# Final combine: loading the two scattered expert results back from DRAM and adding them to the residual, split over two DMA-issuing engines

A Trainium2 kernel in raw Bass, reviewed for correctness before it was run.

## The reference

~~~python
import numpy as np
import jax
import jax.numpy as jnp
def _softmax(x, axis=-1):
    return jax.nn.softmax(x, axis=axis)
def _gelu(x):
    return jax.nn.gelu(x, approximate=True)
def _silu(x):
    return jax.nn.silu(x)
def _sigmoid(x):
    return jax.nn.sigmoid(x)
def _layernorm(x, axis=-1, eps=1e-05):
    m = jnp.mean(x, axis=axis, keepdims=True)
    v = jnp.var(x, axis=axis, keepdims=True)
    return (x - m) / jnp.sqrt(v + eps)
def _scatter_add(tgt, idx, src, axis=0):
    return tgt.at[idx].add(src)
def _segment_sum(src, seg, n):
    return jax.ops.segment_sum(src, seg, n)
kernel_name = 'mk_adj_ffn_d1_adj_r2_d3022d'
def setup_inputs(seed: int=0):
    np.random.seed(seed)
    _w = jnp.asarray
    def _rec_inputs():
        import jax
        import jax.numpy as jnp
        _gk = jax.random.key(seed)
        x = -0.0005207 + 1.001 * jax.random.normal(jax.random.fold_in(_gk, 1), (2048, 128), jnp.float32)
        _w = (1.0 + jnp.arange(2048, dtype=jnp.float32)) ** (-0.5)
        _w = _w / _w.mean()
        _pij = jnp.clip(0.00195312 * _w[:, None] * _w[None, :], 0.0, 1.0)
        _a = jax.random.uniform(jax.random.fold_in(_gk, 2), (2048, 2048)) < _pij
        adj = _a.astype(jnp.int32)
        return (x, adj)
    x, adj = _rec_inputs()
    def _L0_gnn_setup():
        import jax, jax.numpy as jnp
        import numpy as np
        N = 4096
        D_IN = 128
        D_OUT = 128
        NEG_INF = -9000000000000000.0
        key = jax.random.key(seed)
        k1, k2, k3, k4 = jax.random.split(key, 4)
        node_features = jax.random.normal(k1, (N, D_IN), dtype=jnp.float32)
        adjacency_matrix = jax.random.randint(k2, (N, N), 0, 2, dtype=jnp.int32)
        W = jax.random.normal(k3, (D_OUT, D_IN), dtype=jnp.float32) / np.sqrt(D_IN)
        b_W = jnp.zeros((D_OUT,), dtype=jnp.float32)
        a_vec = jax.random.normal(k4, (2 * D_OUT,), dtype=jnp.float32) / np.sqrt(2 * D_OUT)
        b_a = jnp.zeros((1,), dtype=jnp.float32)
        return {'node_features': node_features, 'adjacency_matrix': adjacency_matrix, 'W': W, 'b_W': b_W, 'a_vec': a_vec, 'b_a': b_a}
    _L0_gnn_all = _L0_gnn_setup()
    _L0_gnn_in = {k: v for k, v in _L0_gnn_all.items() if k in ('W', 'b_W', 'a_vec', 'b_a')}
    del _L0_gnn_all
    def _L0_ffn_setup():
        import jax, jax.numpy as jnp
        import numpy as np
        D_IN, D_HID, D_OUT = (128, 256, 128)
        N_EXPERTS, TOP_K = (64, 2)
        B, S = (8, 2048)
        key = jax.random.key(seed)
        ks = jax.random.split(key, 8)
        scale_in = 1.0 / np.sqrt(D_IN)
        scale_hid = 1.0 / np.sqrt(D_HID)
        return {'x': jax.random.normal(ks[0], (B, S, D_IN), dtype=jnp.float32), 'Wr': jax.random.uniform(ks[1], (D_IN, N_EXPERTS), jnp.float32, -scale_in, scale_in), 'br': jax.random.uniform(ks[2], (N_EXPERTS,), jnp.float32, -scale_in, scale_in), 'W1': jax.random.uniform(ks[3], (N_EXPERTS, D_IN, D_HID), jnp.float32, -scale_in, scale_in), 'b1': jax.random.uniform(ks[4], (N_EXPERTS, D_HID), jnp.float32, -scale_in, scale_in), 'W2': jax.random.uniform(ks[5], (N_EXPERTS, D_HID, D_OUT), jnp.float32, -scale_hid, scale_hid), 'b2': jax.random.uniform(ks[6], (N_EXPERTS, D_OUT), jnp.float32, -scale_hid, scale_hid)}
    _L0_ffn_all = _L0_ffn_setup()
    _L0_ffn_in = {k: v for k, v in _L0_ffn_all.items() if k in ('Wr', 'br', 'W1', 'b1', 'W2', 'b2')}
    del _L0_ffn_all
    return {'x': x, 'adj': adj, 'L0_gnn_W': _L0_gnn_in['W'], 'L0_gnn_b_W': _L0_gnn_in['b_W'], 'L0_gnn_a_vec': _L0_gnn_in['a_vec'], 'L0_gnn_b_a': _L0_gnn_in['b_a'], 'L0_ffn_Wr': _L0_ffn_in['Wr'], 'L0_ffn_br': _L0_ffn_in['br'], 'L0_ffn_W1': _L0_ffn_in['W1'], 'L0_ffn_b1': _L0_ffn_in['b1'], 'L0_ffn_W2': _L0_ffn_in['W2'], 'L0_ffn_b2': _L0_ffn_in['b2']}
def reference(x, adj, L0_gnn_W, L0_gnn_b_W, L0_gnn_a_vec, L0_gnn_b_a, L0_ffn_Wr, L0_ffn_br, L0_ffn_W1, L0_ffn_b1, L0_ffn_W2, L0_ffn_b2):
    import jax
    import jax.numpy as jnp
    def _L0_gnn_ref(node_features, adjacency_matrix, W, b_W, a_vec, b_a):
        import jax, jax.numpy as jnp
        import numpy as np
        N = 4096
        D_IN = 128
        D_OUT = 128
        NEG_INF = -9000000000000000.0
        h = node_features @ W.T + b_W
        a1, a2 = (a_vec[:D_OUT], a_vec[D_OUT:])
        e = (h @ a1)[:, None] + (h @ a2)[None, :] + b_a[0]
        e = jnp.where(e > 0, e, 0.2 * e)
        scores = jnp.where(adjacency_matrix > 0, e, jnp.float32(NEG_INF))
        attention = jax.nn.softmax(scores, axis=1)
        h_prime = attention @ h
        return h_prime
    def _L0_ffn_ref(x, Wr, br, W1, b1, W2, b2):
        import jax, jax.numpy as jnp
        import numpy as np
        D_IN, D_HID, D_OUT = (128, 256, 128)
        N_EXPERTS, TOP_K = (64, 2)
        B, S = (8, 2048)
        Bx, Sx, D = x.shape
        xf = x.reshape(-1, D)
        T = xf.shape[0]
        E = Wr.shape[1]
        logits = xf @ Wr + br
        topk_logits, topk_idx = jax.lax.top_k(logits, TOP_K)
        gates = jax.nn.softmax(topk_logits, axis=1)
        combine = jnp.zeros((T, E), xf.dtype).at[jnp.arange(T)[:, None], topk_idx].add(gates)
        out = jnp.zeros((T, W2.shape[-1]), xf.dtype)
        for e in range(E):
            h = jax.nn.relu(xf @ W1[e] + b1[e])
            y = h @ W2[e] + b2[e]
            out = out + combine[:, e:e + 1] * y
        return out.reshape(Bx, Sx, -1)
    x = x + _L0_gnn_ref(_layernorm(x, axis=-1), adj, L0_gnn_W, L0_gnn_b_W, L0_gnn_a_vec, L0_gnn_b_a)
    x = x + _L0_ffn_ref(_layernorm(x, axis=-1)[None], L0_ffn_Wr, L0_ffn_br, L0_ffn_W1, L0_ffn_b1, L0_ffn_W2, L0_ffn_b2)[0]
    return x
_drawn_inputs = setup_inputs
def setup_inputs(seed=0):
    import zlib
    import numpy as np
    out = dict(_drawn_inputs(seed))
    spreads = {'L0_gnn_b_W': (0.0, 0.1)}
    factors = {'L0_ffn_b1': 4.594}
    for name, (base, spread) in spreads.items():
        noise = np.random.default_rng([zlib.crc32(name.encode()), seed]).standard_normal(out[name].shape)
        drawn = base * np.exp(spread * noise) if base else spread * noise
        out[name] = jnp.asarray(drawn.astype(out[name].dtype))
    for name, factor in factors.items():
        out[name] = (out[name] * factor).astype(out[name].dtype)
    return out
~~~

## The kernel before

This version passed the check below.

Parts that the change does not touch are left out, as marked.

~~~python
from contextlib import ExitStack
import concourse.bass as bass
from concourse import mybir
def build(nc, x, adj, weights, biases, w1, b1, w2, b2, out):
    F32, BF16, I32, U32 = mybir.dt.float32, mybir.dt.bfloat16, mybir.dt.int32, mybir.dt.uint32
    ALU, ACT = mybir.AluOpType, mybir.ActivationFunctionType
    AX = mybir.AxisListType
    P = 128
    N, D = x.shape
    T = N // P
    E = b2.shape[0]
    HID = w2.shape[2] * P
    HB = HID // P
    TOPK = 2
    GRP = 4
    START = [0, 4, 8, 10, 12, 14, 15, T]
    NG = len(START) - 1
    SIZE = [START[q + 1] - START[q] for q in range(NG)]
    SLOT = [0, GRP, 0, 2, GRP, GRP + 2, GRP + 3]
    COUNTED = 2
    LAST = [START[q + 1] - 1 for q in range(NG)]
    PLACED = [(0, 0, 10), (0, 1, 10), (0, 2, 11), (0, 3, 11), (1, 4, 14), (1, 5, 15), (1, 6, 15), (1, 7, 15)]
    EARLY = 3
    NORMED = [(5 + 2 * i, 2 * i) for i in range(5)]
    LNS = [(t, t + 2) for t in range(0, T - 2, 2)] + [(T - 2, T - 1), (T - 1, T)]
    CB = 4
    ROW = D + 2
    ID_COL, GATE_COL = D, D + 1
    NB = TOPK * N // P + 1
    NG2 = (NB + 1) // 2
    STRIDE = N + 2
    DUMP = TOPK * N
    PAIRS = NB + E - 1
    UH, UY, UG = 4, 2, 8
    UW, RING, LATE = 4, 48, 4
    PACK = 4
    WORDS = -(-PAIRS // PACK)
    TAB = PACK * WORDS
    assert TOPK * E == P and TAB <= P and NB <= 64 and E <= 64
    EPS = 1e-5
    SLOPE = 0.2
    PENALTY = 2.0 ** 53
    HIGHEST = 3.0e38
    MAGIC = 1.5 * 2.0 ** 23
    ROUND = (P - 1) / (2.0 * P)
    AHEAD = 3
    ctx = ExitStack()
    with ctx:
        def sb(name, shape, dt=F32):
            return ctx.enter_context(nc.sbuf_tensor(name, shape, dt))
        def sem(name):
            return ctx.enter_context(nc.semaphore(name))
        table = nc.dram_tensor("table", (E * STRIDE + TOPK * P, ROW), I32, kind="Internal").ap()
        result = nc.dram_tensor("result", (DUMP + E + TOPK * P, D), F32, kind="Internal").ap()
        HEAD = 8
# ... lines 56 to 74 left out
        w1u = carve(UW * HID).rearrange("p (u h) -> p u h", u=UW)
        y_all = carve(NB * D).rearrange("p (b d) -> p b d", b=NB)
        xT_all = carve(NG2 * 2 * P)
        hT = carve(UH * HB * P).rearrange("p (u b i) -> p u b i", u=UH, b=HB)
# ... lines 79 to 81 left out
        w_later, w_here = (carve(NG2)[0:E, :] for _ in range(2))
        w_done = carve(NB)[0:E, :]
        in_block = carve(P)[0:E, :]
        gidx = carve(NG2).bitcast(I32)
        slot_id = carve(2 * NG2).bitcast(I32)
        slot_gate = carve(2 * NG2)
        rtab = carve(NB).bitcast(I32)[0:1, :]
        comb = carve(T * TOPK * E).rearrange("p (t k e) -> p t k e", t=T, k=TOPK)
        zl = xT_all[:, 0:TOPK * T * D].rearrange("p (k t d) -> p k t d", k=TOPK, t=T)
        xh, xhT = z_r[:, 1, :].rearrange("p (t d) -> p t d", t=T), pt_r[:, 1, :, :].rearrange("p t i -> p (t i)")
        s8 = sb("s8", [P, T])
# ... lines 93 to 104 left out
        iota_i = sb("iota_i", [P, P], I32)
        iota_e, iota_b = iota_p[:, 0:E], iota_p[:, 0:NB]
        ones_f = sb("ones_f", [E, P])
        before_f, upto_f, upto_h = (sb(f"{k}_f", [E + 1, E]) for k in ("before", "upto", "upto_half"))
        steps_i = sb("steps_i", [P, TAB + NB + NG2], I32)
        steps = sb("steps", [P, TAB + NB + NG2])
        pair_of, block_at, slot_at = steps[0:E, 0:TAB], steps[0:E, TAB:TAB + NB], steps[:, TAB + NB:TAB + NB + NG2]
        part = sb("part", [E, P])
        side = sb("side", [E + 1, P])
# ... lines 114 to 167 left out
        bank = [ctx.enter_context(nc.psum_tensor(f"bank{i}", [P, 512], F32)) for i in range(8)]
        OB, M0, M1 = bank[4:6], bank[6], bank[7]
        LB, RB = [M0] * (NG - 2) + [bank[0], bank[1]], [M1] * (NG - 1) + [bank[2]]
# ... lines 171 to 195 left out
        s_norm3 = sem("s_norm3")
        s_lift = sem("s_lift")
        s_lifted = sem("s_lifted")
        s_xT = sem("s_xT")
        s_xTs = sem("s_xTs")
        s_wa = sem("s_wa")
        s_was = sem("s_was")
        s_tr = sem("s_tr")
        s_trs = sem("s_trs")
        s_h = sem("s_h")
        s_hs = sem("s_hs")
        s_pen = sem("s_pen")
        s_z = sem("s_z")
        s_s8 = sem("s_s8")
        s_rv = sem("s_rv")
        s_lo = sem("s_lo")
        s_low = sem("s_low")
        s_lk = sem("s_lk")
        s_pt = sem("s_pt")
        s_ea = sem("s_ea")
        s_o = sem("s_o")
        s_ri = sem("s_ri")
        s_x1 = sem("s_x1")
        s_spread = sem("s_spread")
        s_ve2 = sem("s_ve2")
        s_rstd2 = sem("s_rstd2")
        s_row = sem("s_row")
        s_x2t = sem("s_x2t")
        s_x2s = sem("s_x2s")
        s_lgp = sem("s_lgp")
        s_lg = sem("s_lg")
        s_dve = sem("s_dve")
        s_gd = sem("s_gd")
        s_ge = sem("s_ge")
        s_gate = sem("s_gate")
        s_both = sem("s_both")
        s_cnt = sem("s_cnt")
        s_rk = sem("s_rk")
        s_pos = sem("s_pos")
        s_comb = sem("s_comb")
        s_pl = sem("s_pl")
        s_ct = sem("s_ct")
        s_cts = sem("s_cts")
        s_b2 = sem("s_b2")
        s_base = sem("s_base")
        s_tp = sem("s_tp")
        s_tab = sem("s_tab")
        s_edge = sem("s_edge")
        s_num = sem("s_num")
        s_mark = sem("s_mark")
        s_frac = sem("s_frac")
        s_where = sem("s_where")
        s_step = sem("s_step")
        s_b1 = sem("s_b1")
        s_above = sem("s_above")
        s_gidx = sem("s_gidx")
        s_mask = sem("s_mask")
        s_zero = sem("s_zero")
        s_tri = sem("s_tri")
        e_g = [sem(f"e_g{i}") for i in range(UG)]
        e_w = sem("e_w")
        e_xt = sem("e_xt")
        e_xts = sem("e_xts")
        e_h = sem("e_h")
        e_ha = sem("e_ha")
        e_hb = sem("e_hb")
        e_y = sem("e_y")
        e_acc = sem("e_acc")
        e_gated = sem("e_gated")
        e_put = sem("e_put")
        e_last = sem("e_last")
        d_z = [sem(f"d_z{i}") for i in range(6)]
        s_f1 = sem("s_f1")
        s_f2 = sem("s_f2")
        d_out = sem("d_out")
        s_nm2 = sem("s_nm2")
        block = ctx.enter_context(nc.Block())
        def hp(p, b):
            return bank[2 * (p % 2) + b][:, 0:P]
        def yp(p):
            return bank[4 + p % UY][:, 0:D]
        def xp(b):
            return bank[6 + b % 2][:, 0:2 * P]
        def kept(q):
            return slice(SLOT[q], SLOT[q] + SIZE[q])
        def low(t):
            return low_r[:, t % 2, :]
        def load_words(engine, name, k, i0, i1):
            regs = [engine.alloc_register(f"{name}{i}") for i in range(i0, i1)]
            engine.load(regs, words[0:1, k, i0:i1])
            return [engine.snap(r, min_val=0, max_val=64 ** PACK - 1) for r in regs]
        def field(regs, p, most):
            return nc.s_assert_within(regs[p // PACK] // 64 ** (p % PACK) % 64, 0, most,
                                      skip_runtime_bounds_check_because="the table's numbers are in range by construction")
        def block_of(regs, p):
            return field(regs, p, NB - 1)
        def slot_of(regs, p):
            return field(regs, p, RING - 1)
        @block.sync
        def _(sp):
            xt = x.rearrange("(p t) d -> p t d", p=P)
            for c in range(4):
                sp.dma_start(xs[:, 4 * c:4 * c + 4, :], xt[:, 4 * c:4 * c + 4, :]).then_inc(d_x[c], 16)
            for k in range(TOPK):
                sp.dma_start(b2_s[k * E:(k + 1) * E, :], b2).then_inc(d_bias, 16)
            sp.dma_start(b1_s[:, :], b1).then_inc(d_bias, 16)
            for t in range(8, T):
                sp.wait_ge(s_lk, t - 3)
                e0, ne = (t - 8) * (RING // 8), RING // 8
                sp.dma_start(w2s[:, e0:e0 + ne, :, :], w2[:, e0:e0 + ne, :, :]).then_inc(d_w2, 16)
            for c in range(RING // HEAD):
                if c == 1:
                    sp.wait_ge(s_z, T)
                if c == RING // HEAD - 1:
                    sp.wait_ge(s_lk, T - 1)
                e0 = c * HEAD
                sp.dma_start(w1s[:, e0:e0 + HEAD, :], w1[:, e0:e0 + HEAD, :]).then_inc(d_w1, 16)
            for c in range((E - RING) // LATE):
                e0, u0 = RING + c * LATE, c * LATE
                done = NB + u0 + LATE - 1
                sp.wait_ge(e_w, done)
                sp.dma_start(w1s[:, u0:u0 + LATE, :], w1[:, e0:e0 + LATE, :]).then_inc(d_late1[c], 16)
                sp.wait_ge(e_y, done)
                sp.dma_start(w2s[:, u0:u0 + LATE, :, :], w2[:, e0:e0 + LATE, :, :]).then_inc(d_late2[c], 16)
            sp.wait_ge(e_put, 16 * NB)
            zt = result[0:DUMP, :].rearrange("(k p t) d -> p k t d", k=TOPK, p=P)
            for c in range(2):
                sp.dma_start(zl[:, 0, 8 * c:8 * c + 8, :], zt[:, 0, 8 * c:8 * c + 8, :]).then_inc(d_z[c], 16)
            for c in range(4):
                sp.dma_start(zl[:, 1, 4 * c:4 * c + 4, :], zt[:, 1, 4 * c:4 * c + 4, :]).then_inc(d_z[2 + c], 16)
            ot = out.rearrange("(p t) d -> p t d", p=P)
            for c in range(4):
                sp.wait_ge(s_f2, c + 1)
                sp.dma_start(ot[:, 4 * c:4 * c + 4, :], xs[:, 4 * c:4 * c + 4, :]).then_inc(d_out, 16)
            sp.wait_ge(d_out, 64)
        @block.gpsimd
        def _(pool):
            def link(ins, n=[0]):
                n[0] += 1
                ins.then_inc(s_pl, 1)
                pool.wait_ge(s_pl, n[0])
            def load(t):
                if t >= 4:
                    pool.wait_ge(s_pen, t - 3)
                pool.dma_start(adj_r[:, t % 4, :], adj[t * P:(t + 1) * P, :]).then_inc(d_adj[t % 4], 16)
            pool.memset(expo[:, :], -0.5)
            link(pool.memset(ident[:, :], 0.0))
            pool.affine_select(out=ident[:, :], in_=ident[:, :], compare_op=ALU.not_equal, fill=1.0,
                               base=0, pattern=[[-1, P]], channel_multiplier=1).then_inc(s_const, 1)
            pool.memset(h[:, :, D + 1:D + 2], 1.0).then_inc(s_pool, 1)
            link(pool.memset(ones[:, :], 1.0))
            pool.affine_select(out=before[:, :], in_=ones[:, :], compare_op=ALU.is_gt, fill=0.0,
                               base=0, pattern=[[1, P]], channel_multiplier=-1).then_inc(s_pool, 1)
            pool.affine_select(out=upto[:, :], in_=ones[:, :], compare_op=ALU.is_ge, fill=0.0,
                               base=0, pattern=[[1, P]], channel_multiplier=-1).then_inc(s_pool, 1)
            pool.iota(iota_i[:, :], pattern=[[1, P]], base=0, channel_multiplier=0)
            pool.iota(ids[:, :, :], pattern=[[1, T], [N, TOPK]], base=0, channel_multiplier=T)
            link(pool.iota(pidx_i[:, :], pattern=[[1, 1]], base=0, channel_multiplier=1))
            pool.tensor_copy(iota_p[:, :], iota_i[:, :])
            pool.tensor_copy(pidx[:, :], pidx_i[:, :])
            pool.tensor_copy(rows_out[:, :, :, ID_COL], ids[:, :, :])
            pool.memset(cnt[:, 0, :], 0.0).then_inc(s_pool, 1)
            load(0)
            for c in range(4):
                pool.wait_ge(s_stat, c + 1)
                ct = slice(4 * c, 4 * c + 4)
                pool.tensor_tensor(rstd[:, ct], ve[:, ct], expo[:, ct], ALU.pow).then_inc(s_rstd, 1)
                pool.wait_ge(s_rstd, c + 1)
                pool.tensor_tensor(nm2[:, ct], nm2[:, ct], rstd[:, ct], ALU.mult).then_inc(s_nm, 1)
                if c == 0:
                    load(1)
            load(2)
            load(3)
            def rstd_of(i):
                t0, t1 = LNS[i]
                pool.wait_ge(s_spread, t1)
                pool.tensor_scalar(nm2[:, t0:t1], total[:, t0:t1], -1.0 / D, None, ALU.mult)
                pool.tensor_scalar(ve2[:, t0:t1], spread[:, t0:t1], 1.0 / D ** 3, EPS, ALU.mult, ALU.add).then_inc(s_ve2, 1)
                pool.wait_ge(s_ve2, i + 1)
                pool.tensor_tensor(rstd2[:, t0:t1], ve2[:, t0:t1], expo[:, t0:t1], ALU.pow).then_inc(s_rstd2, 1)
                pool.wait_ge(s_rstd2, i + 1)
                pool.tensor_tensor(nm2[:, t0:t1], nm2[:, t0:t1], rstd2[:, t0:t1], ALU.mult).then_inc(s_nm2, 1)
            def counts(q):
                pool.wait_ge(s_both, q + 1)
                b = both[:, kept(q), :]
                acc = cnt[:, q, :]
                for g in range(SIZE[q] - 1):
                    link(pool.tensor_tensor(cnt_t[:, g % 2, :], acc, b[:, g, :], ALU.add))
                    acc = cnt_t[:, g % 2, :]
                pool.tensor_tensor(cnt[:, q + 1, :], acc, b[:, SIZE[q] - 1, :], ALU.add).then_inc(s_cnt, 1)
            def place(q, t):
                pool.wait_ge(s_pos, q + 1)
                for k in range(TOPK):
                    pool.indirect_dma_start(table[:, :], bass.IndirectOffsetOnAxis(pos[:, t, k:k + 1], 0),
                                            rows_out[:, t, k, :].bitcast(I32), None).then_inc(d_put, 16)
            load(4)
            pool.tensor_copy(before_f[0:E, :], before[0:E, 0:E])
            pool.tensor_copy(upto_f[0:E, :], upto[0:E, 0:E])
            pool.tensor_scalar(upto_h[0:E, :], upto[0:E, 0:E], 0.5, None, ALU.mult)
            pool.tensor_scalar(part[:, :], iota_p[0:E, :], -1.0 / P, ROUND, ALU.mult, ALU.add)
            pool.tensor_scalar(first_row[:, :], pidx[0:E, :], float(STRIDE), -0.5, ALU.mult, ALU.add)
            pool.memset(turn_e[:, :], -1.0)
            pool.iota(steps_i[:, 0:TAB], pattern=[[1, TAB]], base=int(MAGIC), channel_multiplier=-1)
            pool.iota(steps_i[:, TAB:TAB + NB], pattern=[[1, NB]], base=int(MAGIC), channel_multiplier=0)
            link(pool.iota(steps_i[:, TAB + NB:TAB + NB + NG2], pattern=[[P, NG2]], base=0, channel_multiplier=1))
            pool.affine_select(out=turn_e[:, :], in_=turn_e[:, :], compare_op=ALU.not_equal, fill=RING - 1.0,
                               base=1 - RING, pattern=[[1, 1]], channel_multiplier=1)
# ... lines 403 to 440 left out
            pool.wait_ge(s_tab, 1)
            for b in range(NB):
                if b % (2 * UG) == 0 and b < 4 * UG:
                    pool.wait_ge(s_ids, b // (2 * UG) + 1)
                if b == NB - 1:
                    pool.wait_ge(e_last, 1)
                else:
# ... lines 448 to 451 left out
                    pool.wait_ge(e_gated, b + 1)
                pool.indirect_dma_start(result[:, :], bass.IndirectOffsetOnAxis(slot_id[:, b:b + 1], 0),
                                        y_all[:, b, :], None).then_inc(e_put, 16)
        @block.scalar
        def _(act):
# ... lines 457 to 539 left out
            def route_b(q):
                rows = slice(START[q], START[q + 1])
                act.wait_ge(s_gd, q + 1)
                act.activation(ge[:, rows], gd[:, rows], ACT.Exp).then_inc(s_ge, 1)
            for s in range(T):
                scores(s)
                if s == 1:
                    act.wait_ge(s_rows, 1)
                    act.dma_start(table[E * STRIDE:E * STRIDE + TOPK * P, :].rearrange("(p j) w -> p (j w)", j=TOPK),
                                  padrow[:, 1:1 + TOPK, :].rearrange("p j w -> p (j w)").bitcast(I32)).then_inc(d_tail, 16)
                if s >= 3:
                    deviation(s - 3)
                for at, t in NORMED:
                    if s == at:
                        norm(t)
                        norm(t + 1)
                if s == T - 1:
                    route_a(3)
                if s >= 1:
                    evac(s - 1)
                for q in range(EARLY):
                    if s == LAST[q] + 5:
                        route_b(q)
                if s == T - 2:
                    norm(T - 6)
                    norm(T - 5)
            deviation(T - 3)
            route_b(3)
            norm(T - 4)
            norm(T - 3)
            evac(T - 1)
            route_a(4)
            norm(T - 2)
            route_a(5)
            route_b(4)
            deviation(T - 1)
            route_b(5)
            norm(T - 1)
            route_a(6)
            route_b(6)
            for b0, b1_ in ((0, 16), (16, NB)):
                act.activation(y_all[:, b0:b1_, :],
                               ident[:, :].rearrange("p (b d) -> p b d", b=1).to_broadcast([P, b1_ - b0, D]), ACT.Copy, scale=0.0).then_inc(s_zero, 1)
            act.wait_ge(s_tp, 6)
            act.activation(b1p[:, :, :], b1_at.rearrange("p (b i) -> p b i", b=HB), ACT.Copy).then_inc(s_b1, 1)
            def x_evac(g):
                act.wait_ge(e_xt, g + 1)
                act.activation(xT_all[:, 2 * P * g:2 * P * g + 2 * P].rearrange("p (h j i) -> p h j i", h=2, j=2),
                               xp(g).rearrange("p (j h i) -> p h j i", h=2, j=2), ACT.Copy).then_inc(e_xts, 1)
            def relu(p):
                act.wait_ge(e_h, p + 1)
                act.activation(hT[:, p % UH, 0, :], hp(p, 0), ACT.Relu, bias=b1p[:, 0, p:p + 1]).then_inc(e_ha, 1)
            def fetch(p):
                if RING <= p < E and (p - RING) % LATE == 0:
                    act.wait_ge(d_late1[(p - RING) // LATE], 16)
                if p >= UW:
                    act.wait_ge(e_h, p - UW + 1)
                u = slot_of(slots, p)
                act.activation(w1u[:, p % UW, :], w1s[:, bass.ds(u, 1), :].rearrange("p e h -> p (e h)"), ACT.Copy).then_inc(e_w, 1)
            act.wait_ge(d_w1, 16 * (RING // HEAD))
            act.wait_ge(s_tab, 1)
            slots = load_words(act, "act_u", 1, 0, WORDS)
            for p in range(UW - 1):
                fetch(p)
            act.wait_ge(s_b1, 1)
            x_evac(0)
            x_evac(1)
            for p in range(PAIRS):
                relu(p)
                if p % 2 == 1 and p // 2 + 2 < NG2:
                    x_evac(p // 2 + 2)
                if p + UW - 1 < PAIRS:
                    fetch(p + UW - 1)
            for q in range(4):
                act.wait_ge(s_ct, q + 1)
                act.activation(combT[:, q * 512:q * 512 + 512], bank[q][:, :], ACT.Copy).then_inc(s_cts, 1)
        @block.vector
        def _(dve):
            chain = [0]
            def link(ins):
                chain[0] += 1
                ins.then_inc(s_dve, 1)
                dve.wait_ge(s_dve, chain[0])
            def stats(c):
                dve.wait_ge(d_x[c], 16)
                for t in range(4 * c, 4 * c + 4):
                    ins = dve.bn_stats(st[:, t, :], xs[:, t, :])
                link(ins)
                for t in range(4 * c, 4 * c + 4):
                    ins = dve.bn_aggr(mv[:, t, :], st[:, t, :])
                link(ins)
                dve.tensor_scalar(nm2[:, 4 * c:4 * c + 4], mv[:, 4 * c:4 * c + 4, 0], -1.0, None, ALU.mult)
                dve.tensor_scalar(ve[:, 4 * c:4 * c + 4], mv[:, 4 * c:4 * c + 4, 1], EPS, None, ALU.add).then_inc(s_stat, 1)
            def xT_evac(b):
                dve.wait_ge(s_xT, b + 1)
                dve.tensor_copy(xhT[:, 512 * b:512 * b + 512], bank[b][:, :]).then_inc(s_xTs, 1)
            dve.memset(ones_f[:, :], 1.0)
            dve.memset(wide[:, :], float(P))
            dve.memset(side[0:E, :], 1.0)
            dve.memset(side[E:E + 1, :], -float(P))
            for j in range(PACK):
                dve.memset(radix[0:E, j:j + 1], -(64.0 ** j))
                dve.memset(radix[E:E + 1, j:j + 1], 64.0 ** j)
            dve.memset(before_f[E:E + 1, :], 2.0 - P)
            dve.memset(upto_f[E:E + 1, :], 2.0 - P)
            dve.memset(upto_h[E:E + 1, :], 1.0 - P)
            dve.memset(edge[E:E + 1, :], 0.5 / P)
            dve.memset(half[:, :], 0.5)
            dve.memset(padrow[:, :, :], 0.0).then_inc(s_set, 1)
            dve.wait_ge(s_pool, 4)
            dve.wait_ge(s_set, 1)
            dve.tensor_scalar(sidx[0:P // 2, :], pidx[0:P // 2, :], 2.0, None, ALU.mult)
            dve.tensor_scalar(sidx[P // 2:P, :], pidx[P // 2:P, :], 2.0, 1.0 - P, ALU.mult, ALU.add)
            for into in (r_lo, r_hi, r_blk):
                dve.tensor_copy(into[E:E + 1, :], iota_p[E:E + 1, 0:TAB])
            for k in range(1 + TOPK):
                ins = dve.tensor_scalar(padrow[:, k, ID_COL:ID_COL + 1], pidx[:, :], float(DUMP + (E + (k - 1) * P if k else 0)), None, ALU.add)
            ins.then_inc(s_rows, 1)
            for c in range(4):
                stats(c)
            def penalty(t):
                dve.wait_ge(d_adj[t % 4], 16 * (t // 4 + 1))
                if t >= 2:
                    dve.wait_ge(s_z, t - 1)
                dve.tensor_scalar(pen[:, t % 2, :], adj_r[:, t % 4, :], 0, PENALTY, ALU.is_le, ALU.mult).then_inc(s_pen, 1)
            def scores(t):
                if t == 0:
                    dve.wait_ge(s_trs, 4)
                if t >= 3:
                    dve.wait_ge(s_pt, 4 * (t - 2))
                dve.wait_ge(s_pen, t + 1)
                dve.tensor_tensor_reduce(out=z_r[:, t % 3, :], in0=pen[:, t % 2, :], in1=trow[:, :], scale=1.0,
                                         scalar=HIGHEST, op0=ALU.add, op1=ALU.min, accum_out=tneg[:, t:t + 1]).then_inc(s_z, 1)
            def leaky(t):
                dve.wait_ge(s_low, t + 1)
                z = z_r[:, t % 3, :]
                dve.scalar_tensor_tensor(z, z, tneg[:, t:t + 1], low(t), ALU.subtract, ALU.min).then_inc(s_lk, 1)
            def residual(t):
                dve.wait_ge(s_o, t + 1)
                dve.reciprocal(rinv[:, t:t + 1], OB[t % 2][:, D + 1:D + 2]).then_inc(s_ri, 1)
                dve.wait_ge(s_ri, t + 1)
                if t == 0:
                    dve.wait_ge(s_lifted, 1)
                dve.scalar_tensor_tensor(xs[:, t, :], OB[t % 2][:, 0:D], rinv[:, t:t + 1], xs[:, t, :],
                                         ALU.mult, ALU.add, accum_out=total[:, t:t + 1]).then_inc(s_x1, 1)
            def top2(q):
                n = SIZE[q]
                dve.wait_ge(s_lgp, q + 1)
                for g in range(n):
                    ins = dve.max(top8[:, g, :], LB[q][:, E * g:E * g + E])
                link(ins)
                rows = slice(START[q], START[q + 1])
                dve.tensor_tensor(gd[:, rows], top8[:, 0:n, 1], top8[:, 0:n, 0], ALU.subtract).then_inc(s_gd, 1)
                for g in range(n):
# ... lines 694 to 703 left out
            def place(q):
                n = SIZE[q]
                rows = slice(START[q], START[q + 1])
                dve.wait_ge(s_ge, q + 1)
                link(dve.tensor_scalar(gs[:, rows], ge[:, rows], 1.0, None, ALU.add))
# ... lines 709 to 719 left out
            def base(q):
                dve.wait_ge(s_b2, q + 1)
                xq = xs[:, 4 * q:4 * q + 4, :].rearrange("p g d -> p (g d)")
                dve.tensor_tensor(xq, xq, bank[q][:, :], ALU.add).then_inc(s_base, 1)
            xT_evac(0)
            penalty(0)
# ... lines 726 to 771 left out
            dve.wait_ge(s_half, 1)
            dve.tensor_scalar(edge[0:E, :], halves[:, :], MAGIC, 2.0 / P, ALU.subtract, ALU.mult).then_inc(s_edge, 1)
            dve.tensor_scalar(c_e, halves[:, :], 2.0, -2.0 * MAGIC, ALU.mult, ALU.add)
            dve.tensor_scalar(side_e, halves[:, :], 2.0, P - 2.0 * MAGIC, ALU.mult, ALU.add)
            dve.tensor_scalar(w_e, halves[:, :], -1.0, MAGIC + STRIDE // 2, ALU.mult, ALU.add).then_inc(s_num, 1)
            dve.wait_ge(s_tp, 2)
            dve.tensor_scalar(mark[:, :], ends, MAGIC, None, ALU.add).then_inc(s_mark, 1)
            dve.wait_ge(s_mark, 1)
            dve.wait_ge(s_num, 1)
            dve.scalar_tensor_tensor(frac[:, :], last_g, MAGIC, ends[:, 2:3], ALU.subtract, ALU.subtract).then_inc(s_frac, 1)
            dve.tensor_scalar(w_later, block_at[:, 0:NG2], last_g, w_e, ALU.is_gt, ALU.mult)
            dve.tensor_scalar(w_here, block_at[:, 0:NG2], last_g, w_e, ALU.is_equal, ALU.mult)
            dve.tensor_scalar(w_done, block_at, last_e, None, ALU.is_ge)
            dve.wait_ge(s_frac, 1)
            dve.tensor_scalar(in_block, part[:, :], frac[:, :], None, ALU.is_le).then_inc(s_where, 1)
            dve.tensor_scalar(r_blk[0:E, :], pair_of, last_e, None, ALU.is_gt)
            dve.tensor_scalar(r_slot[:, :], pair_of, last_e, turn_e[:, :], ALU.is_gt, ALU.mult).then_inc(s_step, 1)
            dve.wait_ge(s_step, 1)
            dve.tensor_scalar(r_lo[0:E, :], pair_of, last_e, side_e, ALU.is_gt, ALU.mult)
            dve.tensor_scalar(r_hi[0:E, :], pair_of, first_e, c_e, ALU.is_ge, ALU.mult)
            dve.scalar_tensor_tensor(r_hot[:, :], pair_of, first_e, r_blk[0:E, :], ALU.is_ge, ALU.subtract).then_inc(s_step, 1)
            dve.wait_ge(s_tp, 3)
            dve.tensor_tensor(gidx, M1[:, 0:NG2], slot_at, ALU.add).then_inc(s_gidx, 1)
            dve.scalar_tensor_tensor(rtab, iota_b[0:1, :], 1.0, M1[0:1, P:P + NB], ALU.add, ALU.add)
            dve.wait_ge(s_tp, 4)
            dve.tensor_copy(words, coded.rearrange("p (k i) -> p k i", k=2)).then_inc(s_tab, 1)
            dve.wait_ge(s_tp, 5)
            lo, hi = (sides[:, k * P:k * P + TAB] for k in range(2))
            dve.tensor_scalar(above, lo, sidx[:, :], None, ALU.is_le).then_inc(s_above, 1)
            dve.wait_ge(s_above, 1)
            dve.scalar_tensor_tensor(mask, hi, sidx[:, :], above, ALU.is_gt, ALU.mult).then_inc(s_mask, 1)
            dve.wait_ge(s_mask, 1)
            def relu(p):
                dve.wait_ge(e_h, p + 1)
                dve.tensor_scalar(hT[:, p % UH, 1, :], hp(p, 1), b1p[:, 1, p:p + 1], 0.0, ALU.add, ALU.max).then_inc(e_hb, 1)
            def gather(p, b):
                dve.wait_ge(e_y, p + 1)
                if p:
                    dve.wait_ge(e_acc, p)
                y = y_all[:, bass.ds(b, 1), :].rearrange("p b d -> p (b d)")
                dve.scalar_tensor_tensor(y, yp(p), mask[:, p:p + 1], y, ALU.mult, ALU.add).then_inc(e_acc, 1)
            dve.wait_ge(s_zero, 2)
            dve.wait_ge(s_tab, 1)
            blocks = load_words(dve, "dve_b", 0, 0, WORDS)
            dve.wait_ge(s_b1, 1)
            relu(0)
            relu(1)
            for p in range(PAIRS):
                if p + 2 < PAIRS:
                    relu(p + 2)
                gather(p, block_of(blocks, p))
                if p < TOPK * T:
                    t, k = p // TOPK, p % TOPK
                    ins = dve.tensor_scalar(comb[:, t, k, :], iota_e, idxf[:, t, k:k + 1], gate[:, k, t:t + 1], ALU.is_equal, ALU.mult)
                    if p == TOPK * T - 1:
                        ins.then_inc(s_comb, 1)
                for n, (p0, g0, g1) in enumerate(((2 * UG, 0, UG), (NB, UG, NG2))):
                    if p == p0:
                        dve.wait_ge(e_xt, g1)
                    if p0 <= p < p0 + 4:
                        u, j = (p - p0) // 2, (p - p0) % 2
                        at, to = slice(u * P // 2, (u + 1) * P // 2), slice(j * P // 2, (j + 1) * P // 2)
                        dve.tensor_copy(slot_id[to, 2 * g0 + u:2 * g1:2], rows_in[at, g0:g1, j, ID_COL])
                        ins = dve.tensor_copy(slot_gate[to, 2 * g0 + u:2 * g1:2], rows_in[at, g0:g1, j, GATE_COL])
                        if p == p0 + 3:
                            ins.then_inc(s_ids, 1)
            dve.wait_ge(s_ids, 2)
            dve.wait_ge(e_acc, PAIRS)
            dve.tensor_scalar(y_all[:, NB - 1, :], y_all[:, NB - 1, :], slot_gate[:, NB - 1:NB], None, ALU.mult).then_inc(e_last, 1)
            for q in range(4):
                base(q)
            dve.wait_ge(s_base, 4)
            for c in range(2):
                dve.wait_ge(d_z[c], 16)
                ct = slice(8 * c, 8 * c + 8)
                dve.tensor_tensor(xs[:, ct, :], zl[:, 0, ct, :], xs[:, ct, :], ALU.add).then_inc(s_f1, 1)
            for c in range(4):
                dve.wait_ge(d_z[2 + c], 16)
                dve.wait_ge(s_f1, c // 2 + 1)
                ct = slice(4 * c, 4 * c + 4)
                dve.tensor_tensor(xs[:, ct, :], zl[:, 1, ct, :], xs[:, ct, :], ALU.add).then_inc(s_f2, 1)
        @block.tensor
        def _(pe):
            pe.wait_ge(s_prep, 1)
            pe.matmul(bank[4][:, 0:P], w_s[:, :], a2rep[:, :], start=True, stop=True)
            pe.matmul(bank[5][:, 0:1], w_s[:, :], a_s[:, 0:1], start=True, stop=True)
            pe.matmul(bank[6][:, 0:1], bwrep[:, :], a_sum[:, :], start=True, stop=True).then_inc(s_wa, 1)
            pe.wait_ge(s_const, 1)
            def turn_x(b):
                if b < 3:
                    pe.wait_ge(s_norm, b + 1)
                else:
                    pe.wait_ge(s_norm3, 1)
                for c in range(CB):
                    ins = pe.transpose(bank[b][:, P * c:P * c + P], xh[:, CB * b + c, :], ident[:, :])
                ins.then_inc(s_xT, 1)
            def xT_ready(b):
                if b < 3:
                    pe.wait_ge(s_xTs, b + 1)
                else:
                    pe.wait_ge(s_xT3, 1)
            def scores_row(b):
                xT_ready(b)
                pe.matmul(bank[b][:, :], a2w[:, :], xhT[:, 512 * b:512 * b + 512], start=True, stop=True).then_inc(s_tr, 1)
            def project(b):
                xT_ready(b)
                for c in (2 * b, 2 * b + 1):
                    if c >= 4:
                        pe.wait_ge(s_hs, c - 3)
                    for j in range(2):
                        t = 2 * c + j
                        ins = pe.matmul(bank[4 + c % 4][:, j * (D + 1):(j + 1) * (D + 1)], xhT[:, P * t:P * t + P],
                                        wt_s[:, :], start=True, stop=True)
                    ins.then_inc(s_h, 1)
            turn_x(0)
            turn_x(1)
            pe.wait_ge(s_was, 1)
            scores_row(0)
            turn_x(2)
            scores_row(1)
            turn_x(3)
            scores_row(2)
            scores_row(3)
            for b in range(4):
                project(b)
            def turn(t):
                pe.wait_ge(s_lk, t + 1)
                for b in range(4):
                    if t == 0:
                        pe.wait_ge(s_trs, b + 1)
                    else:
                        pe.wait_ge(s_ea, 4 * (t - 1) + b + 1)
                    for c in range(CB):
                        j = CB * b + c
                        ins = pe.transpose(bank[b][:, P * c:P * c + P], z_r[:, t % 3, P * j:P * j + P], ident[:, :])
                    ins.then_inc(s_pt, 1)
            def attend(t):
                if t >= 2:
                    pe.wait_ge(s_x1, t - 1)
                for q in range(EARLY):
                    if t == LAST[q] + 3:
                        route_a(q)
                if t == T - 2:
                    route_b(3)
                if t == T - 1:
                    route_a(4)
                for j in range(T):
                    b = j // CB
                    for q in range(EARLY):
                        if j == T // 4 and t == LAST[q] + 3:
                            route_b(q)
# ... lines 923 to 991 left out
            pe.matmul(M1[:, 0:NG2], in_block, w_here, start=False, stop=True)
            pe.matmul(M1[0:1, P:P + NB], ones_f[0:E - 1, 0:1], w_done[0:E - 1, :], start=True, stop=True).then_inc(s_tp, 1)
            pe.wait_ge(s_step, 1)
            for j in range(PACK):
# ... lines 996 to 1015 left out
            def up(p):
                pe.wait_ge(e_w, p + 1)
                pe.wait_ge(e_xts, min(p, NB - 1) // 2 + 1)
                if p >= 2:
                    pe.wait_ge(e_ha, p - 1)
# ... lines 1021 to 1065 left out
def kernel(**inputs):
# ... lines 1067 to 1086 left out
    aps = [nc.dram_tensor(f"in_{k}", v.shape, mybir.dt.from_np(v.dtype), kind="ExternalInput").ap() for k, v in arrays.items()]
    out = nc.dram_tensor("out", a["x"].shape, mybir.dt.float32, kind="ExternalOutput").ap()
# ... lines 1089 to 1092 left out
~~~

## The change

At the end of the kernel each token's two expert outputs are read back from the `result` scratch in DRAM and added to `xs` before the store. This version loads both halves in four chunks of four token columns, the first choice from the sync engine and the second from the scalar engine, so that issuing proceeds in parallel. The vector engine then finishes one chunk at a time, adding choice 0 and then choice 1, so that the store of chunk 0 can begin while later chunks are still being summed.

~~~diff
--- before.py
+++ after.py
@@ -263,9 +263,9 @@
         e_acc = sem("e_acc")
         e_gated = sem("e_gated")
         e_put = sem("e_put")
         e_last = sem("e_last")
-        d_z = [sem(f"d_z{i}") for i in range(6)]
+        d_z = [sem(f"d_z{i}") for i in range(2 * 4)]
         s_f1 = sem("s_f1")
         s_f2 = sem("s_f2")
         d_out = sem("d_out")
         s_nm2 = sem("s_nm2")
@@ -318,12 +318,10 @@
                 sp.wait_ge(e_y, done)
                 sp.dma_start(w2s[:, u0:u0 + LATE, :, :], w2[:, e0:e0 + LATE, :, :]).then_inc(d_late2[c], 16)
             sp.wait_ge(e_put, 16 * NB)
             zt = result[0:DUMP, :].rearrange("(k p t) d -> p k t d", k=TOPK, p=P)
-            for c in range(2):
-                sp.dma_start(zl[:, 0, 8 * c:8 * c + 8, :], zt[:, 0, 8 * c:8 * c + 8, :]).then_inc(d_z[c], 16)
             for c in range(4):
-                sp.dma_start(zl[:, 1, 4 * c:4 * c + 4, :], zt[:, 1, 4 * c:4 * c + 4, :]).then_inc(d_z[2 + c], 16)
+                sp.dma_start(zl[:, 0, 4 * c:4 * c + 4, :], zt[:, 0, 4 * c:4 * c + 4, :]).then_inc(d_z[c], 16)
             ot = out.rearrange("(p t) d -> p t d", p=P)
             for c in range(4):
                 sp.wait_ge(s_f2, c + 1)
                 sp.dma_start(ot[:, 4 * c:4 * c + 4, :], xs[:, 4 * c:4 * c + 4, :]).then_inc(d_out, 16)
@@ -612,8 +610,12 @@
                     fetch(p + UW - 1)
             for q in range(4):
                 act.wait_ge(s_ct, q + 1)
                 act.activation(combT[:, q * 512:q * 512 + 512], bank[q][:, :], ACT.Copy).then_inc(s_cts, 1)
+            act.wait_ge(e_put, 16 * NB)
+            zt = result[0:DUMP, :].rearrange("(k p t) d -> p k t d", k=TOPK, p=P)
+            for c in range(4):
+                act.dma_start(zl[:, 1, 4 * c:4 * c + 4, :], zt[:, 1, 4 * c:4 * c + 4, :]).then_inc(d_z[4 + c], 16)
         @block.vector
         def _(dve):
             chain = [0]
             def link(ins):
@@ -839,17 +841,15 @@
             dve.wait_ge(e_acc, PAIRS)
             dve.tensor_scalar(y_all[:, NB - 1, :], y_all[:, NB - 1, :], slot_gate[:, NB - 1:NB], None, ALU.mult).then_inc(e_last, 1)
             for q in range(4):
                 base(q)
-            dve.wait_ge(s_base, 4)
-            for c in range(2):
+            for c in range(4):
+                ct = slice(4 * c, 4 * c + 4)
+                dve.wait_ge(s_base, c + 1)
                 dve.wait_ge(d_z[c], 16)
-                ct = slice(8 * c, 8 * c + 8)
                 dve.tensor_tensor(xs[:, ct, :], zl[:, 0, ct, :], xs[:, ct, :], ALU.add).then_inc(s_f1, 1)
-            for c in range(4):
-                dve.wait_ge(d_z[2 + c], 16)
-                dve.wait_ge(s_f1, c // 2 + 1)
-                ct = slice(4 * c, 4 * c + 4)
+                dve.wait_ge(d_z[4 + c], 16)
+                dve.wait_ge(s_f1, c + 1)
                 dve.tensor_tensor(xs[:, ct, :], zl[:, 1, ct, :], xs[:, ct, :], ALU.add).then_inc(s_f2, 1)
         @block.tensor
         def _(pe):
             pe.wait_ge(s_prep, 1)
~~~

## The check

The check is the build for the chip, then a run in the instruction-level simulator with its race detector on. The run must end, and the outputs must be finite and agree with the reference within bounds. The ways it can end:

A. it passes
B. a data race: two accesses to the same memory (SBUF, PSUM or DRAM) that nothing orders, a PSUM bank conflict among them
C. a semaphore race: a wait that different increments can meet, or an increment or clear that is not ordered with a wait and can change what the wait sees
D. deadlock or hang: instructions wait on each other for ever, whether the build finds the cycle, the simulator stops, or the run times out
E. NaN or inf turns up in an output or on the way
F. wrong values: finite, but they differ from the reference by more than the check allows
G. a read of memory that was never written or still holds another tile's data, or an access out of bounds
H. the build refuses the kernel: no space, an operand or instruction that the hardware rules do not allow, or a check of the builder such as low-precision accumulation
I. the chip stops the program with an error

## The review, before the run

**DRAM `result`: scatter, then reload.** The pool engine writes it with NB = 2·2048/128 + 1 = 33 indirect DMAs, each adding 16 to `e_put`. Both readers wait for the full total, 528: the sync engine as before, the scalar engine through the new `act.wait_ge(e_put, 16 * NB)`. No partial count is trusted and nothing clears `e_put`, so two waiters are harmless. The scalar engine builds the same `zt` view and takes `zt[:, 1, 4c:4c+4, :]`.

**SBUF `zl`, an alias of `xT_all`. This place deserves the least trust, because a different queue now overwrites half of it.**
- Size: `xT_all` holds 17·256 = 4352 columns and `zl` needs 2·16·128 = 4096.
- Earlier writers are the scalar engine's `x_evac` calls: two up front plus 15 in the loop, 17 in all.
- The tensor engine's `up` waits for `e_xts` up to 32//2 + 1 = 17, so every evacuation precedes a PE wait.
- PE reads of `xT_all` end with the last `up`. Its result reaches `relu`, then `e_y`, then `gather`.
- The vector engine then runs `dve.wait_ge(e_acc, PAIRS)` and increments `e_last`. The pool engine waits for that before the last put, which completes `e_put`.
- The scalar engine's DMA is therefore behind all old readers and writers by semaphores, not only by program order. The sync engine relied on the same chain.

**Deadlock.** The new wait stands after the four `combT` evacuations and is the last thing the scalar engine does, apart from issuing DMAs. `e_put` needs `e_last`, which needs the pair loop. All scalar work for that loop (`relu`, `fetch`, `x_evac`) is earlier in its stream. The base terms need `s_b2`, which rests on `combT` and `s_cts`, also issued before the wait. The vector engine increments `e_last` before it calls `base`, so no cycle closes.

**`d_z`.** There are eight semaphores. The sync engine raises 0..3 and the scalar engine 4..7, one DMA each. The vector engine waits for 16 on `d_z[c]` and `d_z[4 + c]`. No semaphore is shared by two transfers in flight, so the early increments of an HWDGE transfer cannot satisfy another wait. The two extra semaphores are few: the visible declarations come to about ninety, and the omitted declaration lines are unlikely to approach 256, the count on the core, of which some are reserved.

**`xs`: base, two adds, store.**
- `base(q)` writes columns 4q..4q+3 and raises `s_base` by one, in order on one engine.
- The first add of chunk c touches exactly columns 4c..4c+3 and waits `s_base` ≥ c + 1, so the relaxed wait covers exactly the chunk it needs.
- The first add raises `s_f1` to c + 1. The second add waits `dve.wait_ge(s_f1, c + 1)` before reading the same columns.
- The old wait `c // 2 + 1` matched eight-column chunks. The new one matches four-column chunks.
- The second add raises `s_f2` to c + 1, and the sync engine stores chunk c after that value. Later adds touch other columns while that store runs.
- `s_base`, `s_f1` and `s_f2` each get four increments from one in-order engine, so no foreign increment can meet a wait.

**End of program.** The vector engine waits for every `d_z`, and the sync engine waits `d_out` ≥ 64 for four stores. No transfer is left open.

**Shapes, dtypes, hardware rules.** Each DMA moves fp32 of shape [128, 4, 128] on both sides, with no cast and no transpose, so the scalar queue is legal. It already issues a plain DMA for `table`. The vector adds read two SBUF inputs that both start at partition 0.

**Uninitialised reads.** The eight loads cover both choices and all 16 columns with no gap. Each chunk of `zl` is read only after its own load.

**Numerics.** Each element is still (xs + base) + z0 + z1 in the same order, so results should not move.

Chances: A 94%, B 2%, C 1%, D 1%, E 0.3%, F 0.7%, G 0.3%, H 0.5%, I 0.2%.
Forecast: A.

## The result

The version passed the check. It also gave the right result on a Trainium2 chip.

## Which parts matter

Each of these was run through the same check:

- the change without its part at lines 322 to 325 (from `for c in range(2):`) of the kernel before: failed with a data race ("RaceCondition: Single-core race (core 0) / WRITE(arena) without proper synchronization with prior op WRITE(arena) that updates d_z4 to 16, but this WRITE only waited on d_z4 >= 0. Both are SDMA packets (numbered per (queue, engine) ring, over the whole run, in the order their producers registered them): prior is packets on HWDGE queue of Activation (qActDynamicHW) engines 0,1,2,3,4,5,6,7,8,9,10,11,12,13,14,15 (#3 on engine 0); current is packets on HWDGE queue of SP (qSPDynamicHW) engines 0,1,2,3,4,5,6,7,8,9,10,11,12,13,14,15 (#31 on engine 0): different")
- the change without its part at lines 616 to 616 (from `@block.vector`) of the kernel before: deadlocked ("DeadlockException: Deadlock detected! / simulate(): machine quiescent with 5 timeline(s) still parked — deadlock: /   core 0 I-105: parked on SemWait { wait: SyncWait { sync_type: semaphore, id: 223, ant_name: Some("s_f2"), wait_mode: sem_ge_imm, wait_value: Some(1), wait_reg: None }, receive_overhead_ns: 0 }")
- the change without its part at lines 843 to 851 (from `dve.wait_ge(s_base, 4)`) of the kernel before: failed with a data race ("RaceCondition: Single-core race (core 0) / READ(arena) without proper synchronization with prior op WRITE(arena) that updates d_z1 to 16, but this READ only waited on d_z1 >= 0. The prior op is SDMA packets on HWDGE queue of SP (qSPDynamicHW) engines 0,1,2,3,4,5,6,7,8,9,10,11,12,13,14,15 (#30 on engine 0). / Prior Instruction I-101 :  SP DMACopy out=[dt.float32@arena_set+18048:[[26656, 128], [1, 512]]] in=[dt.float32@result_set+512:[[2048, 128], [1, 512]]] queue=qSPDynamicHW mode=Copy oob_is_err=True cce_op=AluOpType.bypass single_packet=False ant_dge_pr")

## Why

**Two writers of `zl`.** The sync engine now loads choice 0 only, and the scalar engine loads choice 1 only, so the two queues write disjoint halves. The slip would be to leave the old choice 1 loop on the sync engine. The run without the part at lines 322 to 325 shows this: "WRITE(arena) without proper synchronization with prior op WRITE(arena) that updates d_z4 to 16". Counting the sync engine's earlier transfers gives 4 for `x`, 3 for `b2` and `b1`, 8 for `w2`, 6 for `w1` and 8 late ones. That is 29, numbered 0 to 28. Packet #31 is then the third reload transfer, the old choice 1 load of columns 0 to 3. It overwrites what the scalar engine's first load wrote, and neither queue waits for the other. The old loop would also have raised `d_z[4]` and `d_z[5]` a second time. That run stopped before it could show this.

**Chunk size against semaphore.** Each `d_z[c]` now stands for four columns, and the vector engine uses `ct = slice(4 * c, 4 * c + 4)` after `dve.wait_ge(d_z[c], 16)`. The run with the old vector code read eight columns after `d_z[0]` alone. The detector named the missing writer: the transfer that updates d_z1, at `result_set+512`. Since 4·128 = 512, that is the chunk with columns 4 to 7. The old code would also have waited on `d_z[2 + c]` for choice 1, which no longer matches. The run did not get that far.

**Every wait has a producer.** In code order, the sync engine issues its four loads and then reaches `sp.wait_ge(s_f2, c + 1)`. The vector engine does a first add, reaches `dve.wait_ge(d_z[4 + c], 16)`, and only its second add raises `s_f2`. Without the scalar engine's loads nothing raises `d_z[4]`. The vector engine stops before its first second add, and the sync engine waits for that add. The run deadlocked with the sync engine's wait on `s_f2` for value 1 in the message. This is a missing producer, not a cycle. The message does not print the vector engine's wait; it follows from the code.

**Adds on `xs`.** `dve.wait_ge(s_base, c + 1)` covers the four columns that `base(c)` wrote, and `dve.wait_ge(s_f1, c + 1)` covers the first add of the same chunk. With the old `c // 2 + 1` alone, chunk 1 would have asked for 1, a count that chunk 0 already gave. The Trainium skill's page on VectorE perf modes says that order on one engine does not make a read after a write safe there. That single slip was not run.

**Reuse of `xT_all`.** The scalar engine waits for `e_put` to reach 16·33 = 528 before it writes its half. The last of those puts waits for `e_last`, which the vector engine raises after `e_acc` reaches `PAIRS`. The clean run of the detector supports the chain. Its tensor engine links lie partly in left-out lines, and a version that keeps the scalar engine's loads but drops its own `e_put` wait was not run.

The evidence does not settle whether the split is faster, because no timing is shown. The Trainium skill's page on DMA bandwidth and descriptors says that all issuing engines share the same 16 DMA engines, and that issuing from several saves only sequencer time.

## On a chip

The result states that this version also gave the right result on a Trainium2 chip, so correctness there is observed, though other timings are not covered by it. The reads of `zl` rely on full completion counts with one semaphore per transfer, which the Trainium skill's page on DMA bandwidth and descriptors gives as the safe form. Speed on the chip rests on nothing shown.

## The review in hindsight

The forecast was right. What decided it was matching each consumer to its own producer: "The sync engine raises 0..3 and the scalar engine 4..7, one DMA each", the note that the old `c // 2 + 1` fitted eight-column chunks, and the check that the eight loads cover both choices with no gap. The three runs with a part left out failed on the load split, the missing producer and the chunk size, all of which the review had traced.

Two steps were softer than they read. The chain from the last `up` through `relu` and `e_y` to `gather` passes through tensor engine lines that are left out, so it was partly inference.

The semaphore count, "about ninety" visible and "unlikely to approach 256", was an estimate. The deadlock message gives `s_f2` the id 223, which suggests less room than that wording. An id does not say how many semaphores are in use, and the build accepted the kernel, so the forecast was unaffected.

## What to carry to other kernels

When a load is split anew over chunks or issuing engines, list for each semaphore which bytes it now stands for, and check that every consumer slice lies within what it has waited for. Remove the old issuer when a transfer moves to another engine: with both left in, the two queues wrote the same bytes with nothing to order them, and with neither, the consumer waited for ever. Change the producer, the new issuer and the consumer together, since each of the three alone left out made this kernel fail.
